# A change to a kernel

A Trainium2 kernel in raw Bass. Each change is traced through the code before it is run; then its result is given, and at the end why.

## The inputs

From the reference program:

~~~python
kernel_name = 'mk_flamingo_gated_d1_seqx_r8_4f330a'
~~~

The reference program's inputs, by name, type and shape:

~~~text
x: float32 [4, 256, 256]
ctx_1024: float32 [4, 64, 128]
mask_BxS2_bf1: bool [4, 64]
g_xattn: float32 [1]
g_ffn: float32 [1]
L0_xattn_Wq: float32 [256, 2048]
L0_xattn_Wk: float32 [128, 1024]
L0_xattn_Wv: float32 [128, 1024]
L0_xattn_Wo: float32 [2048, 256]
L0_ffn_gate_w: float32 [4, 256]
L0_ffn_w1: float32 [4, 512, 256]
L0_ffn_w3: float32 [4, 512, 256]
L0_ffn_w2: float32 [4, 256, 512]
L0_ffn_sw1: float32 [256, 256]
L0_ffn_sw3: float32 [256, 256]
L0_ffn_sw2: float32 [256, 256]
~~~

## The kernel

This version passes the check below. Parts that the changes do not touch are left out, as marked.

~~~python
import math
from contextlib import ExitStack
import concourse.bass as bass
from concourse import mybir
F32 = mybir.dt.float32
F32R = mybir.dt.float32r
BF16 = mybir.dt.bfloat16
I32 = mybir.dt.int32
U32 = mybir.dt.uint32
U8 = mybir.dt.uint8
ALU = mybir.AluOpType
ACT = mybir.ActivationFunctionType
AX = mybir.AxisListType
P = 128
NB, T, D = 4, 256, 256
S, DV = 64, 128
NH, NG, HD = 16, 8, 128
KD = D // P
NT = NB * T // P
TPB = T // P
NE, H, HS = 4, 512, 256
JE, JS = H // P, HS // P
# ... lines 23 to 25 left out
UPC = 2 * KD * P
FFC = UPC + D
REG = 2 * SW * KD
NBLK = 2 * NT + NE - 1
# ... lines 30 to 35 left out
HALVES = [(0, 4), (4, 8)]
GROUPS = [(0, 4), (4, 8)]
FIRST = (2 * 4 * P - NE * (P - 1) + P - 1) // P
def wait(eng, sem, n):
    if isinstance(n, int) and n <= 0:
        return
    eng.wait_ge(sem, n)
def build(nc, x, ctxT_kv0, mask, gates, kvq, wo, gwT, ffn, ident_c, before_c, out):
    with ExitStack() as ctx:
        def sb(name, shape, dt=F32):
            return ctx.enter_context(nc.sbuf_tensor(name, shape, dt))
        def sem(name):
            return ctx.enter_context(nc.semaphore(name))
        reg = sb("reg", [P, 2 * NB * REG], F32R)
        reg_at = nc.sbuf_base - 2 * NB * REG * 4
        def over(name, at, shape, dt):
            return nc.alloc_sbuf_tensor_at(name, shape, dt, offset=reg_at + at * 4)
        x_sb = sb("x_sb", [P, NT * D])
        xT_hi = sb("xT_hi", [P, KD, NT * P], F32R)
        xT_lo = sb("xT_lo", [P, KD, NT * P], F32R)
        PT_hi = sb("PT_hi", [P, NG, P], F32R)
        PT_lo = sb("PT_lo", [P, NG, P], F32R)
        w_hi = sb("w_hi", [P, JS, FFC], F32R)
        w_lo = sb("w_lo", [P, JS, FFC], F32R)
# ... lines 60 to 62 left out
        xn2 = sb("xn2", [P, 2, D])
        ident = sb("ident", [P, P])
        before = sb("before", [P, NE * NE])
# ... lines 66 to 72 left out
        tg = sb("tg", [P, 2])
        gw_sb = sb("gw_sb", [P, KD * NE])
        gw = sb("gw", [P, KD, 2 * NE], F32R)
# ... lines 76 to 91 left out
        logits = sb("logits", [P, NT, NE])
        lmax = sb("lmax", [P, NT])
        lsub = sb("lsub", [P, NT, NE])
# ... lines 95 to 97 left out
        gt = sb("gt", [P, NT, NE * NE])
        eq = sb("eq", [P, NT, NE * NE])
        rank = sb("rank", [P, NT, NE])
# ... lines 101 to 133 left out
        tok = sb("tok", [P, NBLK], U32)
        A_all = reg[:, 0:NB * REG].rearrange("p (b n) -> p b n", b=NB)
        VO_all = reg[:, NB * REG:].rearrange("p (b n) -> p b n", b=NB)
        A_hi = A_all[:, :, 0:2 * SW].rearrange("p b (k n) -> p k b n", k=KD)
        A_lo = A_all[:, :, 2 * SW:].rearrange("p b (k n) -> p k b n", k=KD)
        VO_hi = VO_all[:, :, 0:2 * SW].rearrange("p b (g n) -> p b g n", g=NG)
        VO_lo = VO_all[:, :, 2 * SW:].rearrange("p b (g n) -> p b g n", g=NG)
        WE = JE * FFC
        e_all = reg[:, 0:NE * 2 * WE].rearrange("p (e n) -> p e n", e=NE)
# ... lines 143 to 152 stand in the diff
        selw = sb("selw", [P, NT * NE, 3, NJ], BF16)
# ... lines 154 to 159 stand in the diff
        raw_wo = probs[:, 0, :].rearrange("p (s n) -> p s n", s=2)
        VT = probs[:, 1, 0:2 * NB * S].rearrange("p (s n) -> p s n", s=2)
        ctx_kv0 = probs[:, 1, 2 * NB * S:2 * NB * S + NB * S + 2 * HD]
# ... lines 163 to 165 left out
        mask_f = xn0[:, 0, :]
        first_tile = probs[:, 0, :].rearrange("p (a n) -> p a n", a=2)
        x2d = nc.dram_tensor("x2d", (NT * P, D), F32, kind="Internal").ap()
# ... lines 169 to 178 stand in the diff
        count_ps = [b[:, 64:64 + NE] for b in route_ps]
        tab_ps = bankR[:, 1, 128:128 + NE * 5 * NJ].rearrange("p (e v j) -> p e v j", e=NE, v=5)
        hid_ps = bankR[:, 0, :]
        ctx_ld, x_ld, const_ld = sem("ctx_ld"), sem("x_ld"), sem("const_ld")
        kvq_ld = [sem(f"kvq_ld{i}") for i in range(2)]
        wo_ld = [sem(f"wo_ld{i}") for i in range(2)]
        ffn_ld = [sem(f"ffn_ld{i}") for i in range(RS)]
        prep = sem("prep")
        onerow_ok, tg_ok, made_ok = sem("onerow_ok"), sem("tg_ok"), sem("made_ok")
        gwhi_ok, gwlo_ok = sem("gwhi_ok"), sem("gwlo_ok")
        kv_ps, k_hi, kv_sb = sem("kv_ps"), sem("k_hi"), sem("kv_sb")
        wq_hi, wq_lo = sem("wq_hi"), sem("wq_lo")
        a_ps, a_hi, a_lo = sem("a_ps"), sem("a_hi"), sem("a_lo")
        vo_ps, vo_hi, vo_lo = sem("vo_ps"), sem("vo_hi"), sem("vo_lo")
        st1, mv_ok, bias_ok, vare_ok, rstd_ok = sem("st1"), sem("mv_ok"), sem("bias_ok"), sem("vare_ok"), sem("rstd_ok")
        mrneg_ok, mhalf_ok = sem("mrneg_ok"), sem("mhalf_ok")
        xn_ok, xt_ps, xt_hi, xt_lo = sem("xn_ok"), sem("xt_ps"), sem("xt_hi"), sem("xt_lo")
        sc_half, mx_half, sub_half, exp_half = sem("sc_half"), sem("mx_half"), sem("sub_half"), sem("exp_half")
        sc_ps, mx_ok, sub_ok, exp_ok = sem("sc_ps"), sem("mx_ok"), sem("sub_ok"), sem("exp_ok")
        den_ok, rcp_ok, p_ok = sem("den_ok"), sem("rcp_ok"), sem("p_ok")
        pt_ps, pt_hi, pt_lo = sem("pt_ps"), sem("pt_hi"), sem("pt_lo")
        pv_ps, x1_ok, st2, mv2_ok = sem("pv_ps"), sem("x1_ok"), sem("st2"), sem("mv2_ok")
        vare2_ok, rstd2_ok, mrneg2_ok, xn2_ok = sem("vare2_ok"), sem("rstd2_ok"), sem("mrneg2_ok"), sem("xn2_ok")
        x2_ps, x2_hi, x2_lo = sem("x2_ps"), sem("x2_hi"), sem("x2_lo")
# ... lines 203 to 214 stand in the diff
        u_ps, h_silu, h_gate, h_ps, h_hi, h_lo, y_ps, y_ok, y_add = [sem(n) for n in (
            "u_ps", "h_silu", "h_gate", "h_ps", "h_hi", "h_lo", "y_ps", "y_ok", "y_add")]
        def split3(eng, acc, l_hi, l_lo, r_hi, r_lo, start, stop, **kw):
            eng.matmul(acc, l_hi, r_hi, start=start, stop=False, **kw)
            eng.matmul(acc, l_hi, r_lo, start=False, stop=False, **kw)
            return eng.matmul(acc, l_lo, r_hi, start=False, stop=stop, **kw)
        def by_head(ap):
            return ap.rearrange("p (h s) -> p h s", s=S)
        def xtile(n):
            return x_sb[:, bass.ds(n * D, D)]
        def cols(n):
            return slice(n * P, (n + 1) * P)
# ... lines 227 to 284 left out
        def _(pe):
# ... lines 286 to 295 left out
            def query_side(g, s):
                pe.wait_ge(kv_sb, g + 1)
                pe.wait_ge(wq_lo, g + 1)
                for hh in range(2):
                    wait(pe, a_lo, (g - 1) * 2 + hh + 1)
                    for k in range(KD):
                        c = hh * D + k * P
                        mm = split3(pe, bankQ[:, hh, k * D:(k + 1) * D], w_hi[:, s, c:c + P], w_lo[:, s, c:c + P],
                                    KT_hi[:, s, :], KT_lo[:, s, :], True, True)
                    mm.then_inc(a_ps, 1)
            def output_side(g, s, n):
                pe.wait_ge(wo_ld[s], (n + 1) * 16)
                for pair in range(2):
                    wait(pe, vo_lo, (g - 1) * 2 + pair + 1)
                    for r in range(2):
                        b = pair * 2 + r
                        for hh in range(2):
                            mm = pe.matmul(bankR[hh * S:(hh + 1) * S, pair, r * D:(r + 1) * D], VT[:, s, b * S:(b + 1) * S],
# ... lines 314 to 323 left out
            def turn_x(b):
                pe.wait_ge(xn_ok, (b + 1) * TPB)
                wait(pe, xt_lo, b)
                for par in range(TPB):
                    for k in range(KD):
                        c = (par * KD + k) * P
                        mm = pe.transpose(turn_ps[:, c:c + P], xn0[:, par, k * P:(k + 1) * P], ident[:, :])
                mm.then_inc(xt_ps, 1)
            def scores_half(n, hf):
# ... lines 333 to 336 left out
                for k in range(KD):
                    mm = split3(pe, acc, xT_hi[:, k, cols(n)], xT_lo[:, k, cols(n)],
# ... lines 339 to 346 left out
            def turn_p(n, q):
                if q == 0:
                    pe.wait_ge(p_ok, n + 1)
                for g in range(NG // 2):
                    c = (q * NG // 2 + g) * P
                    mm = pe.transpose(bankR[:, q, g * P:(g + 1) * P], probs[:, n % 2, c:c + P], ident[:, :])
                mm.then_inc(pt_ps, 1)
            def attend(n, q):
# ... lines 355 to 359 left out
                for g in range(q * NG // 2, (q + 1) * NG // 2):
                    mm = split3(pe, pv_acc[n], PT_hi[:, g, :], PT_lo[:, g, :], VO_hi[:, n // TPB, g, :], VO_lo[:, n // TPB, g, :],
                                g == 0, g == NG - 1)
                if q == 1:
                    mm.then_inc(pv_ps, 1)
            def attend_and_turn(n):
                for q in range(2):
                    attend(n, q)
                    if n + 1 < NT:
                        turn_p(n + 1, q)
                    if q == 0 and n >= 2:
# ... lines 371 to 408 stand in the diff
                pe.wait_ge(keep_ok, h + 1)
                if h == 0:
                    pe.wait_ge(made_ok, 2)
# ... lines 412 to 414 left out
                pe.matmul(place_ps[h][:, t0:t1, :], earlier[:, :], keep16[:, t0:t1, :], start=True, stop=False, skip_group_check=True)
                for t in range(t1 - 1):
                    a = max(t + 1, t0)
                    pe.matmul(place_ps[h][:, a:t1, :], ones16[:, :], keep16[:, t, :].unsqueeze(1).to_broadcast([P, t1 - a, NE]),
                              start=False, stop=t == t1 - 2, skip_group_check=True)
                for t in range(t1):
                    mm = pe.matmul(count_ps[h], ones16[:, :], keep16[:, t, :], start=False, stop=t == t1 - 1, skip_group_check=True)
                mm.then_inc(place_done, 1)
            def token_table(h):
                pe.wait_ge(sel_ok, h + 1)
                if h == 0:
                    pe.wait_ge(pt_lo, 2 * NT)
                else:
                    pe.wait_ge(wgt_ok, 1)
                for t in range(GROUPS[h][1]):
                    for e in range(NE):
                        mm = pe.matmul(tab_ps[:, e, 0:2, :], spot[:, t * NE + e, :], sel[:, t * NE + e, :, :],
                                       start=t + e == 0, stop=t == GROUPS[h][1] - 1, skip_group_check=True)
                mm.then_inc(tok_ps, 1)
            def weight_table(h):
# ... lines 435 to 439 left out
                for t in range(GROUPS[h][1]):
                    for e in range(NE):
                        mm = pe.matmul(tab_ps[:, e, 2:5, :], spot[:, t * NE + e, :], selw[:, t * NE + e, :, :],
                                       start=t + e == 0, stop=t == GROUPS[h][1] - 1, skip_group_check=True)
                mm.then_inc(wgt_ps, 1)
            def turn_block(i):
                pe.wait_ge(gx_ld[i % 4], 16 * (i // 4 + 1))
                if i == 0:
                    pe.wait_ge(lg_rd, NT)
                wait(pe, g_lo, i)
                for k in range(KD):
                    mm = pe.transpose(turn_ps[:, k * P:(k + 1) * P], x_blk[:, i % 4, k * P:(k + 1) * P], ident[:, :])
                mm.then_inc(g_ps, 1)
            def expert_of(i):
                if i in (0, FIRST):
                    pe.wait_ge(list_ok, 1 if i == 0 else 2)
                return pe.value_load(exp_of[0:1, i:i + 1], min_val=0, max_val=NE - 1)
            def up_block(i, e, between):
# ... lines 458 to 464 stand in the diff
                    for k in range(KD):
                        o = (mat * KD + k) * P
                        mm = split3(pe, up_ps[i % 2][:, mat, :], gT_hi[:, i % 2, k * P:(k + 1) * P], gT_lo[:, i % 2, k * P:(k + 1) * P],
                                    hi[:, :, o:o + P], lo[:, :, o:o + P], k == 0, k == KD - 1)
                        if mat + k == 0:
                            between()
                    mm.then_inc(u_ps, 1)
            def turn_hidden(i):
                pe.wait_ge(h_gate, i + 1)
                wait(pe, h_lo, i)
                for j in range(JE):
                    mm = pe.transpose(hid_ps[:, j * P:(j + 1) * P], hid_f[:, i % 2, j * P:(j + 1) * P], ident[:, :])
                mm.then_inc(h_ps, 1)
            def down_block(i, e):
# ... lines 479 to 482 left out
                for j in range(JE):
                    o = slice(j * P, (j + 1) * P)
                    mm = split3(pe, y_acc, hT_hi[:, i % 2, o], hT_lo[:, i % 2, o], hi[:, j, UPC:FFC], lo[:, j, UPC:FFC],
# ... lines 486 to 520 left out
            turn_x2(0)
            pe.wait_ge(gwlo_ok, 1)
            for n in range(2, 5):
                scores(n + 3)
                attend_and_turn(n)
                turn_x2(n - 1)
            attend_and_turn(5)
            attend(6, 0)
            turn_x2(4)
# ... lines 530 to 583 stand in the diff
                if i + 1 < NBLK:
# ... lines 585 to 590 stand in the diff
                    weight_table(1)
            turn_hidden(NBLK - 1)
            down_block(NBLK - 1, e[NBLK - 1])
        @block.scalar
        def _(act):
            def split_wq(g, s, n):
                act.wait_ge(kvq_ld[s], (n + 1) * 16)
                wait(act, a_ps, (g - 1) * 2)
                act.copy(w_hi[:, s, 0:2 * D], raw_kvq[:, s, 2 * HD:KVQ]).then_inc(wq_hi, 1)
# ... lines 600 to 622 left out
            def normal_x(b):
                wait(act, xt_ps, b)
                for n in range(b * TPB, (b + 1) * TPB):
                    act.activation(xn0[:, n % TPB, :], xtile(n), ACT.Identity, bias=mrneg[:, n:n + 1],
                                   scale=rstd[:, n:n + 1]).then_inc(xn_ok, 1)
# ... lines 628 to 631 left out
            def exponent(n):
                act.wait_ge(sub_ok, n + 1)
                act.activation(probs[:, n % 2, :], probs[:, n % 2, :], ACT.Exp, scale=SCALE).then_inc(exp_ok, 1)
            def split_p(n, q):
                act.wait_ge(pt_ps, n * 2 + q + 1)
                act.copy(PT_hi[:, q * NG // 2:(q + 1) * NG // 2, :],
                         bankR[:, q, :].rearrange("p (g n) -> p g n", n=P)).then_inc(pt_hi, 1)
            def normal_x2(n):
                act.wait_ge(mrneg2_ok, n + 1)
                if n >= 2:
                    act.wait_ge(x2_ps, n - 1)
                    act.wait_ge(x2_st[n % 2], 16 * (n // 2))
# ... lines 644 to 650 stand in the diff
                if m < JS:
                    act.wait_ge(a_ps, 2 * NG)
                    to = w_hi[:, m, :]
                else:
                    e, j = divmod(m - JS, JE)
                    act.wait_ge(*((sc_ps, 2 * TPB + e * TPB) if e < NE - 1 else (pv_ps, 2 * TPB)))
                    if e == NE - 2:
# ... lines 658 to 685 stand in the diff
                if i in (0, FIRST):
                    act.wait_ge(list_ok, 1 if i == 0 else 2)
                    act.wait_ge(tokt_ok, 1 if i == 0 else 2)
                c = act.value_load(col[0:1, i:i + 1], min_val=0, max_val=(NE * NJ if i < FIRST else NCOL) - 1)
                act.copy(tok[:, i:i + 1], tok_tab[:, bass.ds(c, 1)]).then_inc(tok_ok, 1)
                return c
            def out_block(i, c):
                act.wait_ge(y_ps, i + 1)
                if i in (0, FIRST):
                    act.wait_ge(wgt_ok, 1 if i == 0 else 2)
                wait(act, y_add, 16 * (i - 3))
                act.activation(y_blk[:, i % 4, :], y_acc, ACT.Copy,
                               scale=(wgt_first if i < FIRST else wgt_tab)[:, bass.ds(c, 1)]).then_inc(y_ok, 1)
# ... lines 699 to 741 left out
            for n in range(2, 5):
# ... lines 743 to 746 left out
                normal_x2(n - 1)
                split_w(2 * n + 3)
                split_p(n + 1, 0)
            split_p(5, 1)
            split_x2(3)
            exponent(7)
            split_p(6, 0)
            normal_x2(4)
            split_p(6, 1)
            split_w(12)
            split_p(7, 0)
# ... lines 758 to 809 stand in the diff
        @block.vector
        def _(dve):
            def split_kv(g, s):
                dve.wait_ge(k_hi, g + 1)
                dve.tensor_tensor(KT_lo[:, s, :], bankP[:, s, 0:NB * S], KT_hi[:, s, :].bitcast(F32), ALU.subtract)
                wait(dve, vo_ps, (g - 1) * 2)
                dve.tensor_copy(VT[:, s, :], bankP[:, s, NB * S:]).then_inc(kv_sb, 1)
# ... lines 817 to 868 left out
            def finish_x(h):
                t0, t1 = HALVES[h]
# ... lines 871 to 877 left out
            def split_p(n, q):
                dve.wait_ge(pt_hi, n * 2 + q + 1)
                o = slice(q * NG // 2, (q + 1) * NG // 2)
                dve.tensor_tensor(PT_lo[:, o, :], bankR[:, q, :].rearrange("p (g n) -> p g n", n=P),
                                  PT_hi[:, o, :].bitcast(F32), ALU.subtract).then_inc(pt_lo, 1)
            def add_attention(n):
                dve.wait_ge(pv_ps, n + 1)
                b = n // TPB
                dve.scalar_tensor_tensor(xtile(n), pv_acc[n], tga[:, b:b + 1], xtile(n), ALU.mult, ALU.add).then_inc(x1_ok, 1)
            def statistics(n):
                dve.wait_ge(x1_ok, n + 1)
                dve.bn_stats(stats2[:, n * 6:n * 6 + 6], xtile(n)).then_inc(st2, 1)
            def aggregate(n):
                dve.wait_ge(st2, n + 1)
# ... lines 892 to 944 stand in the diff
                dve.wait_ge(route, k + 1)
                dve.tensor_scalar(slot[:, a:z], place[:, a:z], P - 1, None, ALU.bitwise_and).then_inc(route, 1)
# ... lines 947 to 953 stand in the diff
                a, z = GROUPS[h][0] * NE, GROUPS[h][1] * NE
# ... lines 955 to 968 stand in the diff
                dve.reciprocal(lrcp[:, t0:t1], lsum[:, t0:t1]).then_inc(wpart, 1)
                dve.wait_ge(wpart, k + 2)
                dve.tensor_tensor(lexp[:, t0:t1, :], lexp[:, t0:t1, :], lrcp[:, t0:t1].unsqueeze(2).to_broadcast([P, t1 - t0, NE]),
                                  ALU.mult).then_inc(wpart, 1)
                dve.wait_ge(wpart, k + 3)
                dve.tensor_tensor(comb[:, a:z].rearrange("p (t e) -> p t e", e=NE), lexp[:, t0:t1, :], keep[:, t0:t1, :],
                                  ALU.mult).then_inc(wpart, 1)
                dve.wait_ge(wpart, k + 4)
                dve.tensor_copy(val[:, a:z, 2], comb[:, a:z]).then_inc(wpart, 1)
                dve.wait_ge(wpart, k + 5)
                dve.tensor_tensor(cres[:, a:z], comb[:, a:z], val[:, a:z, 2], ALU.subtract).then_inc(comb_ok, 1)
                dve.wait_ge(comb_ok, h * 3 + 1)
                dve.tensor_copy(val[:, a:z, 3], cres[:, a:z]).then_inc(comb_ok, 1)
                dve.wait_ge(comb_ok, h * 3 + 2)
                dve.tensor_tensor(val[:, a:z, 4], cres[:, a:z], val[:, a:z, 3], ALU.subtract).then_inc(comb_ok, 1)
                dve.wait_ge(comb_ok, h * 3 + 3)
                dve.tensor_tensor(selw[:, a:z, :, :], hit[:, a:z, :].unsqueeze(2).to_broadcast([P, n, 3, NJ]),
                                  val[:, a:z, 2:5].unsqueeze(3).to_broadcast([P, n, 3, NJ]), ALU.mult).then_inc(selw_ok, 1)
            def list_first():
                dve.wait_ge(settled, 1)
                dve.tensor_scalar(nblk[:, :], count_i[:, :], 7, None, ALU.logical_shift_right).then_inc(lists, 1)
                dve.wait_ge(lists, 1)
                dve.tensor_tensor_scan(blk_end[:, 1:], ones4[:, :], nblk[:, :], 0.0, ALU.mult, ALU.add).then_inc(lists, 1)
                dve.wait_ge(lists, 2)
                dve.tensor_scalar(full_end[:, 1:], blk_end[:, 1:], float(FIRST), None, ALU.min).then_inc(lists, 1)
                dve.wait_ge(lists, 3)
                dve.tensor_tensor(taken[:, 0:NE], full_end[:, 1:], full_end[:, 0:NE], ALU.subtract).then_inc(lists, 1)
                dve.tensor_tensor(past[:, 0:FIRST, :], iota_i[:, 0:FIRST].unsqueeze(2).to_broadcast([P, FIRST, NE]),
                                  full_end[:, 1:].unsqueeze(1).to_broadcast([P, FIRST, NE]), ALU.is_ge).then_inc(lists, 1)
                dve.wait_ge(lists, 4)
                dve.tensor_scalar(skip[:, :], taken[:, 0:NE], -1.0, float(NJ), ALU.mult, ALU.add).then_inc(lists, 1)
                dve.tensor_tensor(ahead[:, :], taken[:, 1:], taken[:, 0:NE], ALU.subtract).then_inc(lists, 1)
                list_end(0, FIRST, 0.0, 7)
# ... lines 1002 to 1025 left out
            def read_tokens(h):
                dve.wait_ge(tok_ps, h + 1)
                with nc.allow_low_precision("small whole numbers"):
                    dve.tensor_reduce(tok_tab[:, 0:NE * NJ].rearrange("p (e j) -> p e j", e=NE),
                                      tab_ps[:, :, 0:2, :].rearrange("p e v j -> p e j v"), AX.X, ALU.add).then_inc(tokt_ok, 1)
                dve.wait_ge(tokt_ok, h + 1)
# ... lines 1032 to 1114 left out
            for n in range(2, 6):
# ... lines 1116 to 1120 left out
                aggregate(n - 1)
# ... lines 1122 to 1125 left out
                read_logits(n - 2)
                split_p(n + 1, 0)
            add_attention(5)
            split_p(6, 1)
            statistics(5)
            aggregate(5)
# ... lines 1132 to 1192 stand in the diff
                    read_weights(1)
            split_hidden(NBLK - 1)
        @block.gpsimd
        def _(pool):
            def split_wq(g, s):
                pool.wait_ge(wq_hi, g + 1)
                pool.tensor_tensor(w_lo[:, s, 0:2 * D], raw_kvq[:, s, 2 * HD:KVQ], w_hi[:, s, 0:2 * D].bitcast(F32),
                                   ALU.subtract).then_inc(wq_lo, 1)
            def finish_x(h):
                t0, t1 = HALVES[h]
# ... lines 1203 to 1210 left out
            def scale_x2(n):
# ... lines 1212 to 1216 left out
                pool.tensor_scalar(mrneg2[:, n:n + 1], mv2[:, n * 2:n * 2 + 1], -1.0, rstd2[:, n:n + 1], ALU.mult, ALU.mult).then_inc(mrneg2_ok, 1)
            def split_w(m):
                pool.wait_ge(wf_hi, m + 1)
                if m < JS:
                    lo, hi = w_lo[:, m, :], w_hi[:, m, :]
                else:
                    e, j = divmod(m - JS, JE)
                    lo, hi = (w[:, e, j * FFC:(j + 1) * FFC] for w in (e_lo, e_hi))
                pool.tensor_tensor(lo, raw[:, (m + 2) % RS, :], hi.bitcast(F32), ALU.subtract).then_inc(wf_lo, 1)
            def raise_e(h):
                t0, t1 = GROUPS[h]
# ... lines 1228 to 1236 stand in the diff
                        pool.wait_ge(x2_st[s], 32 if i == 0 else 64)
                pool.wait_ge(tok_ok, i + 1)
                wait(pool, g_ps, i - 3)
                pool.indirect_dma_start(out=x_blk[:, i % 4, :], out_offset=None, in_=x2d[:, :],
                                        in_offset=bass.IndirectOffsetOnAxis(ap=tok[:, i:i + 1], axis=0),
                                        bounds_check=NT * P - 1).then_inc(gx_ld[i % 4], 16)
            def scatter(i):
# ... lines 1244 to 1246 left out
                wait(pool, y_add, 16 * i)
# ... lines 1248 to 1279 left out
            for n in range(2, 5):
                split_w(2 * n + 1)
                scale_x2(n - 1)
                split_w(2 * n + 2)
                normal_p(n + 2)
            split_w(11)
            scale_x2(4)
            normal_p(7)
            split_w(12)
            scale_x2(5)
            split_w(13)
            scale_x2(6)
            split_w(14)
            scale_x2(7)
# ... lines 1294 to 1306 stand in the diff
                    gather(i + FIRST)
def kernel(x, ctx_1024, mask_BxS2_bf1, g_xattn, g_ffn, L0_xattn_Wq, L0_xattn_Wk, L0_xattn_Wv, L0_xattn_Wo,
           L0_ffn_gate_w, L0_ffn_w1, L0_ffn_w3, L0_ffn_w2, L0_ffn_sw1, L0_ffn_sw3, L0_ffn_sw2):
# ... lines 1310 to 1316 left out
    wqT = a(L0_xattn_Wq).reshape(D, NG, 2, HD).transpose(1, 3, 2, 0).reshape(NG, HD, 2 * D)
# ... lines 1318 to 1339 left out
    for name, v in arrays.items():
        v = np.ascontiguousarray(v)
        feed[f"{name}_dram"] = v
        args.append(nc.dram_tensor(f"{name}_dram", v.shape, _mybir.dt.from_np(v.dtype), kind="ExternalInput").ap())
# ... lines 1344 to 1347 left out
~~~

## The check

Each version is built for the chip and then run in the instruction-level simulator with its race detector on. The run must end, and the outputs must be finite and agree with the reference within bounds. A version can fail by a data race, a semaphore race, a deadlock, NaN or inf, wrong values, a read of memory that it has not written, or a refusal by the build. The simulator fills memory that was never written with NaN and refuses most reads of bytes that still belong to an earlier tile. The race detector takes semaphore waits and drains, with what follows from them, as order. Queue order serves between TensorE's matmuls and transposes, except in the row-tile case below; on another engine it does not order a compute instruction's write after an earlier compute instruction's read, whatever the distance. It also counts as data races, when nothing orders them, two engines on one PSUM bank and 32-partition quadrant, reads included; two matmuls from different row tiles of one tiling mode into one bank and quadrant; and two Pool instructions in which different Q7 cores both read or both write the same 16 partitions, the cores being counted from each operand's start partition. A wait on an engine's compute instruction covers its earlier compute instructions. Most reads of SBUF or PSUM bytes last written under another tensor's name are refused, padding included.

## Change 1, to the kernel above

~~~diff
--- before.py
+++ after.py
@@ -143,10 +143,7 @@
         e_hi, e_lo = e_all[:, :, 0:WE], e_all[:, :, WE:]
         SP2, SP3 = (NB + 2) * REG, (NB + 3) * REG
         spot = over("spot", SP2, [P, NT * NE, P], BF16)
-        s_hid = over("s_hid", SP2 + 2048, [P, 2, HS], F32)
-        s_y = over("s_y", SP2 + 2560, [P, 2, D], F32)
-        sT_hi = over("sT_hi", SP2 + 3072, [P, 2, HS], F32R)
-        sT_lo = over("sT_lo", SP2 + 3584, [P, 2, HS], F32R)
+        sT = [over("sT_first", SP3, [P, 2, JS, 4 * P], F32R), over("sT_rest", SP2 + 2048, [P, 2, JS, 4 * P], F32R)]
         hT = over("hT", SP3, [P, 2, 2, H], F32R)
         hT_hi, hT_lo = hT[:, :, 0, :], hT[:, :, 1, :]
         sel = nc.alloc_sbuf_tensor_at("sel", [P, NT * NE, 2, NJ], BF16, offset=bias_at)
@@ -154,6 +151,7 @@
         gT_hi = over("gT_hi", SP3 + 2048, [P, 2, KD * P], F32R)
         gT_lo = over("gT_lo", SP3 + 2560, [P, 2, KD * P], F32R)
         hid_f = over("hid_f", SP3 + 3072, [P, 2, H], F32)
+        s_hid = hid_f
         x_blk = probs[:, 0, :].rearrange("p (s n) -> p s n", s=4)
         y_blk = probs[:, 1, :].rearrange("p (s n) -> p s n", s=4)
         raw_kvq = raw
@@ -169,10 +167,11 @@
         bankP, bankQ, bankR, bankS = [ctx.enter_context(nc.psum_tensor(f"bank{c}", [P, 2, 512], F32)) for c in "PQRS"]
         scores_ps = [bankP, bankQ]
         up_ps = [bankP, bankQ]
-        su_ps = [bankP[:, 0, :], bankP[:, 1, :]]
-        sh_ps, sd_ps = bankQ[:, 0, 0:HS], bankQ[:, 1, 0:D]
+        su_ps = [(bankP[:, 0, :], bankP[:, 1, :]), (bankQ[:, 0, :], bankR[:, 0, :])]
         turn_ps = bankS[:, 0, :]
         y_acc = bankS[:, 1, 0:D]
+        sd_ps = [bankQ[:, 1, 0:D], y_acc]
+        x2t_ps = [bankS[:, int(n == NT - 2), 0:D] for n in range(NT)]
         pv_acc = [{NT - 3: bankP[:, 0, 0:D], NT - 2: bankP[:, 1, 0:D]}.get(n, y_acc) for n in range(NT)]
         route_ps = [bankQ[:, 1, :], bankR[:, 1, :]]
         place_ps = [b[:, 0:NT * NE].rearrange("p (t e) -> p t e", e=NE) for b in route_ps]
@@ -203,12 +202,12 @@
         x2_st = [sem(f"x2_st{i}") for i in range(2)]
         wf_hi, wf_lo = sem("wf_hi"), sem("wf_lo")
         lg_ps, lg_rd = sem("lg_ps"), sem("lg_rd")
+        largest = sem("largest")
         lsub_ok, lexp_ok, keep_ok, place_done = sem("lsub_ok"), sem("lexp_ok"), sem("keep_ok"), sem("place_done")
         lists, route, spot_ok, sel_ok, comb_ok, wpart = sem("lists"), sem("route"), sem("spot_ok"), sem("sel_ok"), sem("comb_ok"), sem("wpart")
         selw_ok, tok_ps, wgt_ps, settled, list_ok = sem("selw_ok"), sem("tok_ps"), sem("wgt_ps"), sem("settled"), sem("list_ok")
         tokt_ok, wgt_ok, tok_ok = sem("tokt_ok"), sem("wgt_ok"), sem("tok_ok")
-        s_up, s_silu, s_gate, s_ps, s_hi, s_lo, s_dn, s_out = [sem(n) for n in (
-            "s_up", "s_silu", "s_gate", "s_ps", "s_hi", "s_lo", "s_dn", "s_out")]
+        s_up, s_silu, s_gate, s_hi, s_lo, s_dn = [sem(n) for n in ("s_up", "s_silu", "s_gate", "s_hi", "s_lo", "s_dn")]
         xf_ok, base_st = sem("xf_ok"), sem("base_st")
         gx_ld = [sem(f"gx_ld{i}") for i in range(4)]
         g_ps, g_hi, g_lo = sem("g_ps"), sem("g_hi"), sem("g_lo")
@@ -371,38 +370,39 @@
                         gate_logits(n - 2)
             def turn_x2(n):
                 pe.wait_ge(xn2_ok, n + 1)
-                wait(pe, lg_rd, n)
+                if n == NT - 2:
+                    pe.wait_ge(x1_ok, NT)
+                else:
+                    wait(pe, lg_rd, min(n, NT - 2))
                 for k in range(KD):
-                    mm = pe.transpose(turn_ps[:, k * P:(k + 1) * P], xn2[:, n % 2, k * P:(k + 1) * P], ident[:, :])
+                    mm = pe.transpose(x2t_ps[n][:, k * P:(k + 1) * P], xn2[:, n % 2, k * P:(k + 1) * P], ident[:, :])
                 mm.then_inc(x2_ps, 1)
             def gate_logits(n):
                 pe.wait_ge(x2_lo, n + 1)
                 for k in range(KD):
                     for i, half in enumerate((xT_hi, xT_lo)):
-                        mm = pe.matmul(turn_ps[:, 0:2 * NE], half[:, k, cols(n)], gw[:, k, :], start=k + i == 0, stop=k + i == KD)
+                        mm = pe.matmul(x2t_ps[n][:, 0:2 * NE], half[:, k, cols(n)], gw[:, k, :], start=k + i == 0, stop=k + i == KD)
                 mm.then_inc(lg_ps, 1)
-            def shared_up(n):
-                pe.wait_ge(x2_lo, n + 1)
-                wait(pe, s_gate, n - 1)
-                mats = "p s (m k n) -> p k m s n"
+            def shared_up(u, mat):
+                hf, j = divmod(u, JS)
+                t = slice(hf * 4 * P, (hf + 1) * 4 * P)
+                pe.wait_ge(x2_lo, 4 * hf + 4)
+                wait(pe, s_gate, u - 1)
                 for k in range(KD):
-                    mm = split3(pe, su_ps[n % 2], xT_hi[:, k, cols(n)], xT_lo[:, k, cols(n)],
-                                w_hi[:, :, 0:UPC].rearrange(mats, m=2, k=KD)[:, k], w_lo[:, :, 0:UPC].rearrange(mats, m=2, k=KD)[:, k],
-                                k == 0, k == KD - 1)
+                    c = slice((mat * KD + k) * P, (mat * KD + k + 1) * P)
+                    mm = split3(pe, su_ps[j][mat], w_hi[:, j, c], w_lo[:, j, c], xT_hi[:, k, t], xT_lo[:, k, t], k == 0, k == KD - 1)
                 mm.then_inc(s_up, 1)
-            def shared_turn(n):
-                pe.wait_ge(s_gate, n + 1)
-                wait(pe, s_lo, n)
+            def shared_down(n):
+                hf = n // 4
+                pe.wait_ge(s_lo, JS * (hf + 1))
+                wait(pe, xf_ok, n - 1)
+                if n == 0:
+                    pe.wait_ge(settled, 1)
+                if n == 1:
+                    pe.wait_ge(lg_rd, NT - 1)
                 for j in range(JS):
-                    mm = pe.transpose(sh_ps[:, j * P:(j + 1) * P], s_hid[:, n % 2, j * P:(j + 1) * P], ident[:, :])
-                mm.then_inc(s_ps, 1)
-            def shared_down(n):
-                pe.wait_ge(s_lo, n + 1)
-                wait(pe, s_out, n)
-                for j in range(JS):
-                    o = slice(j * P, (j + 1) * P)
-                    mm = split3(pe, sd_ps, sT_hi[:, n % 2, o], sT_lo[:, n % 2, o], w_hi[:, j, UPC:FFC], w_lo[:, j, UPC:FFC],
-                                j == 0, j == JS - 1)
+                    mm = split3(pe, sd_ps[n % 2], sT[hf][:, 0, j, cols(n % 4)], sT[hf][:, 1, j, cols(n % 4)],
+                                w_hi[:, j, UPC:FFC], w_lo[:, j, UPC:FFC], j == 0, j == JS - 1)
                 mm.then_inc(s_dn, 1)
             def places(h):
                 t0, t1 = GROUPS[h]
@@ -458,7 +458,7 @@
                 pe.wait_ge(g_lo, i + 1)
                 wait(pe, h_gate, i - 1)
                 if i == 0:
-                    pe.wait_ge(s_gate, NT)
+                    pe.wait_ge(s_gate, 2 * JS)
                 hi = e_hi[:, bass.ds(e, 1), :].rearrange("p a (j c) -> p (a j) c", c=FFC)
                 lo = e_lo[:, bass.ds(e, 1), :].rearrange("p a (j c) -> p (a j) c", c=FFC)
                 for mat in range(2):
@@ -530,54 +530,43 @@
             turn_p(7, 0)
             attend(6, 1)
             turn_p(7, 1)
+            gate_logits(4)
             attend(7, 0)
-            gate_logits(4)
+            turn_x2(5)
             attend(7, 1)
-            turn_x2(5)
             pe.wait_ge(wf_lo, JS)
-            pe.wait_ge(x1_ok, NT - 2)
-            shared_up(0)
+            pe.wait_ge(x1_ok, NT - 1)
+            shared_up(0, 0)
             places(0)
+            shared_up(0, 1)
             gate_logits(5)
-            pe.wait_ge(x1_ok, NT - 1)
-            shared_up(1)
             turn_x2(6)
-            shared_turn(0)
-            shared_up(2)
+            pe.wait_ge(pt_lo, 2 * NT)
+            shared_up(1, 0)
+            turn_x2(7)
+            shared_up(1, 1)
             gate_logits(6)
-            shared_turn(1)
-            pe.wait_ge(settled, 1)
-            shared_down(0)
-            shared_up(3)
-            turn_x2(7)
-            shared_turn(2)
-            shared_down(1)
+            shared_up(2, 0)
+            shared_up(2, 1)
             gate_logits(7)
             token_table(0)
-            shared_up(4)
-            shared_turn(3)
+            shared_down(0)
+            shared_down(1)
+            shared_up(3, 0)
+            shared_up(3, 1)
             shared_down(2)
-            shared_up(5)
-            shared_turn(4)
             shared_down(3)
-            shared_up(6)
-            shared_turn(5)
+            e = [expert_of(0)]
             shared_down(4)
-            shared_up(7)
-            shared_turn(6)
             shared_down(5)
-            e = [expert_of(0)]
+            shared_down(6)
             turn_block(0)
-            shared_turn(7)
-            shared_down(6)
             pe.wait_ge(wf_lo, NM)
             for i in range(NBLK):
                 if i + 1 < NBLK:
                     turn_block(i + 1)
                 if i == 1:
-                    pe.wait_ge(s_out, NT)
-                if i == 2:
-                    token_table(1)
+                    pe.wait_ge(xf_ok, NT)
                 up_block(i, e[i], lambda: turn_hidden(i - 1) if i > 0 else shared_down(7))
                 if i == 0:
                     places(1)
@@ -585,6 +574,8 @@
                     e.append(expert_of(i + 1))
                 if i == 1:
                     weight_table(0)
+                if i == 2:
+                    token_table(1)
                 if i > 0:
                     down_block(i - 1, e[i - 1])
                 if i == 5:
@@ -644,7 +635,7 @@
                 act.activation(xn2[:, n % 2, :], xtile(n), ACT.Identity, bias=mrneg2[:, n:n + 1], scale=rstd2[:, n:n + 1]).then_inc(xn2_ok, 1)
             def split_x2(n):
                 act.wait_ge(x2_ps, n + 1)
-                act.copy(xT_hi[:, :, cols(n)], turn_ps[:, 0:D].rearrange("p (k n) -> p k n", k=KD)).then_inc(x2_hi, 1)
+                act.copy(xT_hi[:, :, cols(n)], x2t_ps[n].rearrange("p (k n) -> p k n", k=KD)).then_inc(x2_hi, 1)
             def split_w(m):
                 s = (m + 2) % RS
                 act.wait_ge(ffn_ld[s], (m // RS + 1) * 16)
@@ -658,28 +649,29 @@
                         act.wait_ge(pv_ps, TPB)
                     to = e_hi[:, e, j * FFC:(j + 1) * FFC]
                 act.copy(to, raw[:, s, :]).then_inc(wf_hi, 1)
-            def shared_silu(n):
-                act.wait_ge(s_up, n + 1)
-                wait(act, s_ps, n - 1)
-                act.activation(s_hid[:, n % 2, :], su_ps[n % 2][:, 0:HS], ACT.Silu).then_inc(s_silu, 1)
-            def shared_split(n):
-                act.wait_ge(s_ps, n + 1)
-                wait(act, s_dn, n - 1)
-                act.copy(sT_hi[:, n % 2, :], sh_ps).then_inc(s_hi, 1)
-            def shared_out(n):
-                act.wait_ge(s_dn, n + 1)
-                wait(act, xf_ok, n - 1)
-                act.activation(s_y[:, n % 2, :], sd_ps, ACT.Copy, scale=tg[:, 1:2]).then_inc(s_out, 1)
+            def shared_silu(u):
+                act.wait_ge(s_up, 2 * u + 1)
+                if u == 0:
+                    act.wait_ge(pv_ps, NT)
+                wait(act, s_lo, u - 1)
+                act.activation(s_hid[:, u % 2, :], su_ps[u % JS][0], ACT.Silu).then_inc(s_silu, 1)
+            def shared_split(u):
+                act.wait_ge(s_gate, u + 1)
+                act.copy(sT[u // JS][:, 0, u % JS, :], s_hid[:, u % 2, :]).then_inc(s_hi, 1)
             def split_block(i):
                 act.wait_ge(g_ps, i + 1)
                 wait(act, u_ps, 2 * (i - 1))
                 act.copy(gT_hi[:, i % 2, :], turn_ps[:, 0:D]).then_inc(g_hi, 1)
             def silu_block(i):
                 act.wait_ge(u_ps, 2 * i + 1)
+                if i == 0:
+                    act.wait_ge(s_lo, 2 * JS)
                 wait(act, h_ps, i - 1)
                 act.activation(hid_f[:, i % 2, :], up_ps[i % 2][:, 0, :], ACT.Silu).then_inc(h_silu, 1)
             def split_hidden(i):
                 act.wait_ge(h_ps, i + 1)
+                if i == 0:
+                    act.wait_ge(s_dn, NT)
                 wait(act, y_ps, i - 1)
                 act.copy(hT_hi[:, i % 2, :], hid_ps).then_inc(h_hi, 1)
             def tokens_of(i):
@@ -758,52 +750,46 @@
             split_x2(4)
             split_w(13)
             split_p(7, 1)
+            normal_x2(5)
+            split_w(14)
+            split_x2(5)
             act.wait_ge(lsub_ok, 1)
             t1 = GROUPS[0][1]
             act.activation(lexp[:, 0:t1, :], lsub[:, 0:t1, :], ACT.Exp).then_inc(lexp_ok, 1)
             act.activation(warm[:, :], mhalf[:, 0:1], ACT.Silu)
-            normal_x2(5)
-            split_w(14)
-            split_x2(5)
+            normal_x2(6)
             shared_silu(0)
             split_w(15)
-            normal_x2(6)
-            shared_silu(1)
+            split_w(16)
+            normal_x2(7)
             split_x2(6)
             shared_split(0)
-            normal_x2(7)
+            split_x2(7)
+            shared_silu(1)
+            split_w(17)
+            shared_split(1)
             shared_silu(2)
-            shared_split(1)
-            split_w(16)
-            shared_out(0)
+            shared_split(2)
+            c = [tokens_of(0)]
             shared_silu(3)
-            split_x2(7)
-            shared_split(2)
-            split_w(17)
-            c = []
-            for n in range(4, NT):
-                shared_out(n - 3)
-                shared_silu(n)
-                shared_split(n - 1)
-                for i in range(max(2 * n - 9, 0), min(2 * n - 7, FIRST)):
-                    c.append(tokens_of(i))
-            shared_out(NT - 3)
+            c.append(tokens_of(1))
+            shared_split(3)
+            for i in range(2, FIRST - 1):
+                c.append(tokens_of(i))
             split_block(0)
-            shared_split(NT - 1)
-            shared_out(NT - 2)
+            c.append(tokens_of(FIRST - 1))
             for i in range(NBLK):
                 if i + 1 < NBLK:
                     split_block(i + 1)
                 if i > 0:
                     split_hidden(i - 1)
-                if i > 1 and i + FIRST - 1 - (i == 2) < NBLK:
-                    c.append(tokens_of(i + FIRST - 1 - (i == 2)))
-                if i == 0:
-                    shared_out(NT - 1)
+                if i > 2 and i + FIRST - 1 < NBLK:
+                    c.append(tokens_of(i + FIRST - 1))
                 silu_block(i)
                 if i > 0:
                     out_block(i - 1, c[i - 1])
                 if i == 2:
+                    c.append(tokens_of(FIRST))
                     c.append(tokens_of(FIRST + 1))
             split_hidden(NBLK - 1)
             out_block(NBLK - 1, c[NBLK - 1])
@@ -892,53 +878,62 @@
                 dve.bn_aggr(mv2[:, n * 2:n * 2 + 2], stats2[:, n * 6:n * 6 + 6]).then_inc(mv2_ok, 1)
             def split_x2(n):
                 dve.wait_ge(x2_hi, n + 1)
-                dve.tensor_tensor(xT_lo[:, :, cols(n)], turn_ps[:, 0:D].rearrange("p (k n) -> p k n", k=KD),
+                dve.tensor_tensor(xT_lo[:, :, cols(n)], x2t_ps[n].rearrange("p (k n) -> p k n", k=KD),
                                   xT_hi[:, :, cols(n)].bitcast(F32), ALU.subtract).then_inc(x2_lo, 1)
             def read_logits(n):
                 dve.wait_ge(lg_ps, n + 1)
-                dve.tensor_reduce(logits[:, n, :], turn_ps[:, 0:2 * NE].rearrange("p (i e) -> p e i", i=2), AX.X, ALU.add).then_inc(lg_rd, 1)
-            def shared_gate(n):
-                dve.wait_ge(s_silu, n + 1)
-                dve.tensor_tensor(s_hid[:, n % 2, :], su_ps[n % 2][:, HS:2 * HS], s_hid[:, n % 2, :], ALU.mult).then_inc(s_gate, 1)
-            def shared_split(n):
-                dve.wait_ge(s_hi, n + 1)
-                dve.tensor_tensor(sT_lo[:, n % 2, :], sh_ps, sT_hi[:, n % 2, :].bitcast(F32), ALU.subtract).then_inc(s_lo, 1)
+                dve.tensor_reduce(logits[:, n, :], x2t_ps[n][:, 0:2 * NE].rearrange("p (i e) -> p e i", i=2), AX.X, ALU.add).then_inc(lg_rd, 1)
+            def shared_gate(u):
+                dve.wait_ge(s_silu, u + 1)
+                dve.wait_ge(s_up, 2 * u + 2)
+                dve.tensor_tensor(s_hid[:, u % 2, :], su_ps[u % JS][1], s_hid[:, u % 2, :], ALU.mult).then_inc(s_gate, 1)
+            def shared_split(u):
+                dve.wait_ge(s_hi, u + 1)
+                dve.tensor_tensor(sT[u // JS][:, 1, u % JS, :], s_hid[:, u % 2, :],
+                                  sT[u // JS][:, 0, u % JS, :].bitcast(F32), ALU.subtract).then_inc(s_lo, 1)
+            def add_shared(n):
+                dve.wait_ge(s_dn, n + 1)
+                dve.scalar_tensor_tensor(xtile(n), sd_ps[n % 2], tg[:, 1:2], xtile(n), ALU.mult, ALU.add).then_inc(xf_ok, 1)
+            def below_largest(h):
+                t0, t1 = GROUPS[h]
+                lg = logits[:, t0:t1, :]
+                dve.wait_ge(lg_rd, t1)
+                dve.tensor_reduce(lmax[:, t0:t1], lg, AX.X, ALU.max).then_inc(largest, 1)
+                dve.wait_ge(largest, h + 1)
+                dve.tensor_tensor(lsub[:, t0:t1, :], lg, lmax[:, t0:t1].unsqueeze(2).to_broadcast([P, t1 - t0, NE]),
+                                  ALU.subtract).then_inc(lsub_ok, 1)
             def choose(h):
                 t0, t1 = GROUPS[h]
-                k, nt = h * 10, t1 - t0
+                k, nt = h * 9, t1 - t0
                 lg = logits[:, t0:t1, :]
                 def pairs(ap):
                     return ap[:, t0:t1, :].rearrange("p t (e j) -> p t e j", e=NE)
                 dve.wait_ge(lg_rd, t1)
                 dve.wait_ge(made_ok, 2)
-                dve.tensor_reduce(lmax[:, t0:t1], lg, AX.X, ALU.max).then_inc(route, 1)
                 dve.tensor_tensor(pairs(gt), lg.unsqueeze(2).to_broadcast([P, nt, NE, NE]),
                                   lg.unsqueeze(3).to_broadcast([P, nt, NE, NE]), ALU.is_gt).then_inc(route, 1)
                 dve.tensor_tensor(pairs(eq), lg.unsqueeze(2).to_broadcast([P, nt, NE, NE]),
                                   lg.unsqueeze(3).to_broadcast([P, nt, NE, NE]), ALU.is_equal).then_inc(route, 1)
-                dve.wait_ge(route, k + 1)
-                dve.tensor_tensor(lsub[:, t0:t1, :], lg, lmax[:, t0:t1].unsqueeze(2).to_broadcast([P, nt, NE]),
-                                  ALU.subtract).then_inc(lsub_ok, 1)
-                dve.wait_ge(route, k + 3)
+                dve.wait_ge(route, k + 2)
                 dve.tensor_tensor(eq[:, t0:t1, :], eq[:, t0:t1, :], before[:, :].unsqueeze(1).to_broadcast([P, nt, NE * NE]),
                                   ALU.mult).then_inc(route, 1)
+                dve.wait_ge(route, k + 3)
+                dve.tensor_tensor(gt[:, t0:t1, :], gt[:, t0:t1, :], eq[:, t0:t1, :], ALU.add).then_inc(route, 1)
                 dve.wait_ge(route, k + 4)
-                dve.tensor_tensor(gt[:, t0:t1, :], gt[:, t0:t1, :], eq[:, t0:t1, :], ALU.add).then_inc(route, 1)
+                dve.tensor_reduce(rank[:, t0:t1, :], pairs(gt), AX.X, ALU.add).then_inc(route, 1)
                 dve.wait_ge(route, k + 5)
-                dve.tensor_reduce(rank[:, t0:t1, :], pairs(gt), AX.X, ALU.add).then_inc(route, 1)
-                dve.wait_ge(route, k + 6)
                 dve.tensor_scalar(keep16[:, t0:t1, :], rank[:, t0:t1, :], 2.0, None, ALU.is_lt).then_inc(keep_ok, 1)
                 dve.tensor_scalar(rest[:, t0:t1, :], rank[:, t0:t1, :], 2.0, None, ALU.is_ge).then_inc(wpart, 1)
                 dve.tensor_scalar(keep[:, t0:t1, :], rank[:, t0:t1, :], 2.0, tg[:, 1:2], ALU.is_lt, ALU.mult).then_inc(wpart, 1)
-                dve.wait_ge(wpart, h * 8 + 1)
+                dve.wait_ge(wpart, h * 3 + 1)
                 dve.tensor_tensor(rest[:, t0:t1, :], rest[:, t0:t1, :], from_end[:, t0:t1].unsqueeze(2).to_broadcast([P, nt, NE]),
                                   ALU.mult).then_inc(wpart, 1)
             def settle(h):
                 t0, t1 = GROUPS[h]
                 a, z = t0 * NE, t1 * NE
-                k = h * 10 + 6
+                k = h * 9 + 5
                 dve.wait_ge(place_done, h + 1)
-                dve.wait_ge(wpart, h * 8 + 3)
+                dve.wait_ge(wpart, h * 3 + 3)
                 dve.tensor_tensor(place[:, a:z].rearrange("p (t e) -> p t e", e=NE), place_ps[h][:, t0:t1, :], rest[:, t0:t1, :],
                                   ALU.add).then_inc(route, 1)
                 dve.tensor_scalar(count_i[:, :], count_ps[h], float(h * (P - 1)), None, ALU.add).then_inc(settled, 1)
@@ -947,7 +942,7 @@
                 dve.tensor_scalar(blk[:, a:z], place[:, a:z], 7, None, ALU.logical_shift_right).then_inc(route, 1)
             def spots(h, t0, t1):
                 a, z = t0 * NE, t1 * NE
-                dve.wait_ge(route, h * 10 + 9)
+                dve.wait_ge(route, h * 9 + 8)
                 dve.tensor_tensor(spot[:, a:z, :], iota_j[:, :].unsqueeze(1).to_broadcast([P, z - a, P]),
                                   slot[:, a:z].unsqueeze(2).to_broadcast([P, z - a, P]), ALU.is_equal).then_inc(spot_ok, 1)
             def select(h):
@@ -955,14 +950,14 @@
                 n = z - a
                 dve.tensor_tensor(hit[:, a:z, :], iota_j[:, 0:NJ].unsqueeze(1).to_broadcast([P, n, NJ]),
                                   blk[:, a:z].unsqueeze(2).to_broadcast([P, n, NJ]), ALU.is_equal).then_inc(route, 1)
-                dve.wait_ge(route, h * 10 + 10)
+                dve.wait_ge(route, h * 9 + 9)
                 dve.wait_ge(spot_ok, 2 * h + 2)
                 dve.tensor_tensor(sel[:, a:z, :, :], hit[:, a:z, :].unsqueeze(2).to_broadcast([P, n, 2, NJ]),
                                   val[:, a:z, 0:2].unsqueeze(3).to_broadcast([P, n, 2, NJ]), ALU.mult).then_inc(sel_ok, 1)
             def weigh(h):
                 t0, t1 = GROUPS[h]
                 a, z = t0 * NE, t1 * NE
-                n, k = z - a, h * 8 + 3
+                n, k = z - a, h * 5 + 6
                 dve.wait_ge(lexp_ok, h + 1)
                 dve.tensor_reduce(lsum[:, t0:t1], lexp[:, t0:t1, :], AX.X, ALU.add).then_inc(wpart, 1)
                 dve.wait_ge(wpart, k + 1)
@@ -1132,61 +1127,61 @@
             split_p(7, 0)
             split_x2(4)
             add_attention(6)
+            statistics(6)
             split_p(7, 1)
+            aggregate(6)
+            read_logits(4)
+            below_largest(0)
             choose(0)
-            read_logits(4)
-            statistics(6)
-            aggregate(6)
-            settle(0)
             split_x2(5)
             add_attention(7)
             statistics(7)
             aggregate(7)
-            shared_gate(0)
+            settle(0)
             spots(0, 0, 2)
             read_logits(5)
+            shared_gate(0)
+            split_x2(6)
+            spots(0, 2, 4)
+            split_x2(7)
+            shared_split(0)
             shared_gate(1)
-            split_x2(6)
-            shared_split(0)
-            spots(0, 2, 4)
             read_logits(6)
+            select(0)
+            shared_split(1)
+            list_first()
             shared_gate(2)
-            shared_split(1)
-            select(0)
-            shared_gate(3)
-            split_x2(7)
-            shared_split(2)
-            list_first()
             read_logits(7)
             read_tokens(0)
-            shared_gate(4)
+            add_shared(0)
+            shared_split(2)
+            add_shared(1)
+            below_largest(1)
+            shared_gate(3)
+            add_shared(2)
             shared_split(3)
-            shared_gate(5)
-            shared_split(4)
-            weigh(0)
-            shared_gate(6)
-            shared_split(5)
-            shared_gate(7)
-            shared_split(6)
+            for n in range(3, 7):
+                add_shared(n)
             split_block(0)
-            shared_split(7)
+            add_shared(7)
             choose(1)
             for i in range(NBLK):
                 if i + 1 < NBLK:
                     split_block(i + 1)
-                if i == 2:
-                    read_tokens(1)
                 if i > 0:
                     split_hidden(i - 1)
                 gate_block(i)
                 if i == 0:
                     settle(1)
+                    weigh(0)
                     spots(1, 4, 6)
-                    spots(1, 6, 8)
                 if i == 1:
                     read_weights(0)
+                    spots(1, 6, 8)
                     select(1)
                     list_rest()
+                if i == 2:
+                    read_tokens(1)
                 if i == 4:
                     weigh(1)
                 if i == 5:
@@ -1228,9 +1223,6 @@
                 pool.wait_ge(lsub_ok, h + 1)
                 pool.tensor_tensor(lexp[:, t0:t1, :], euler[:, t0 * NE:t1 * NE].rearrange("p (t e) -> p t e", e=NE),
                                    lsub[:, t0:t1, :], ALU.pow).then_inc(lexp_ok, 1)
-            def add_shared(n):
-                pool.wait_ge(s_out, n + 1)
-                pool.tensor_tensor(xtile(n), xtile(n), s_y[:, n % 2, :], ALU.add).then_inc(xf_ok, 1)
             def gather(i):
                 if i in (0, FIRST):
                     for s in range(2):
@@ -1294,13 +1286,10 @@
             split_w(15)
             split_w(16)
             split_w(17)
-            add_shared(0)
-            for n in range(1, 6):
-                add_shared(n)
-                gather(n - 1)
-            add_shared(6)
-            add_shared(7)
+            for i in range(FIRST - 1):
+                gather(i)
             raise_e(1)
+            gather(FIRST - 1)
             for i in range(NBLK):
                 scatter(i)
                 if i + FIRST < NBLK:
~~~

### Trace

1. Hunks in order.
- Overlays: `s_hid`, `s_y`, `sT_hi`, `sT_lo` go; `sT_first` at SP3, `sT_rest` at SP2+2048, `s_hid = hid_f`.
- PSUM: `su_ps` is P0/P1 and Q0/R0; `sd_ps` is Q1 and S1; `x2t_ps` is S0, but S1 for n=6.
- Semaphores: `largest` added; `s_ps`, `s_out` dropped.
- PE: transposed shared up by unit u=0..3 and mat; shared turn removed; order changed; `token_table(1)` moved.
- ACT: silu and split per unit, `shared_out` removed, order changed.
- DVE: `add_shared` arrives, `below_largest` split from `choose`, route and wpart recounted, `weigh(0)` later.
- Pool: `add_shared` removed, `raise_e(1)` between gathers.

2. Overlay sizes. `VO_hi` spreads 2*SW over 8 groups of D=256, so SW=1024 and REG=4096. `spot` takes 32*128 bf16, 2048 words, SP2..+2048. `sT_rest` is 2*2*512=2048 words, filling SP2+2048..4096. `sT_first` takes SP3..+2048, exactly the bytes of `hT`; gT takes 2048..3072, `hid_f` 3072..4096. `e_all` ends at 4*2*3072=24576=SP2. Among the overlays from SP2 on, only `sT_first`/`hT` and the older VO share bytes.

3. Can `s_hid` or `sT` overwrite VO still being read? Unit 0's silu has `act.wait_ge(pv_ps, NT)`, after attend(7,1). DVE's sT writes follow `s_hi`. Closed. `hT`: `split_hidden(0)` has `act.wait_ge(s_dn, NT)`, so all shared downs have read sT; the DVE part follows `h_hi`. `hid_f`: `silu_block(0)` waits `s_lo` 4, DVE's last read, itself after ACT's `s_hi` 4. Each read finds bytes written under its own name.

4. Operands. The up matmul takes stationary `w_hi[:, j, c]` [128,128], moving xT [128,512], out one 2 KiB bank: hidden by token, as the Trainium skill's `lhsT.T @ rhs` gives. Column (mat*KD+k)*P matches the old `(m k n)` layout. Down takes `sT[hf][:,0,j,cols(n%4)]` [hidden, 128 tokens] against [hidden, 256]. Shapes and meaning agree. `add_shared` has one PSUM tensor input, legal on VectorE.

5. Unit counts. u=0: `s_up` 1 and 2; silu waits 1, gate waits 2. u=2: PE waits `x2_lo` 8 and `s_gate` 1, so P0/P1 were consumed; silu waits `s_lo` 1. u=3: `s_gate` 2, silu `s_up` 7, gate 8. `shared_down(3)` waits `s_lo` 2, `shared_down(4)` `s_lo` 4. All consistent.

6. Banks P, Q, R. P0/P1 held attention 5 and 6; `pe.wait_ge(x1_ok, NT - 1)` is 7 adds, so both are read. Q0/R0: `pe.wait_ge(pt_lo, 2 * NT)` precedes shared_up(1,0), covering the last splits out of R0 and, through them, scores(7). Q1: places(0) then `shared_down(0)` behind `settled` 1, whose settle instruction follows the place read on DVE. `up_block(1)` on Q follows `xf_ok` NT. `hid_ps` on R0 comes after `s_gate` 4. No collision found.

7. Bank S. turn_x2(6) goes to S1 where attention 7 sat: `x1_ok` NT. turn_x2(7) to S0 waits `lg_rd` min(7,6)=6, logits 5 read. shared_down(1) into S1 waits `lg_rd` 7, logits 6 read. shared_down(3) waits `xf_ok` 2, after add_shared(1). shared_down(7) waits 6. `down_block(0)` comes after `xf_ok` 8. turn_block(0) on S0 waits `lg_rd` 8. Ordered throughout.

8. Does `add_shared` write x while `normal_x2` reads it? `s_dn` comes after PE passed turn_x2(7), hence `xn2_ok` 8. DVE's own statistics reads are covered by aggregate's `st2` waits. That write is safe.

9. Recounts. Route per group: gt 1, eq 2, product 3, sum 4, rank 5, place 6, slot 7, blk 8, hit 9; waits k+2..k+5, 9h+8, 9h+9 match. Wpart: choose(0) 1-3, choose(1) 4-6, weigh(0) 7-11 with k=6, weigh(1) 12-16 with k=11; settle waits 3 and 6. They agree with the new order, as choose(1) precedes weigh(0).

10. `lexp_ok`: ACT raises it for group 0, Pool for group 1, and `weigh(0)` now waits for 1 after both may run. Can Pool's increment meet it? `raise_e(1)` follows gather(3), which waits `tok_ok` 4; ACT's tokens come after its Exp on the same engine, and a wait on an engine's compute instruction covers its earlier compute instructions. Pool's increment is therefore second, and no semaphore race arises.

11. Bank R1. choose(1) follows read_tokens(0), so `keep_ok` 2 keeps places(1) off that read. weight_table(0)'s waits are left out; if it waits `selw_ok` 1, that now follows settle(1). token_table(1) waits `wgt_ok` 1 and `sel_ok` 2. read_tokens(1) overwrites `tok_tab` after gate_block(2), so ACT's tokens_of(0..4) are done.

12. Deadlock walk, middle. PE: shared_up(0,0), places(0), shared_up(0,1), gate_logits(5), turn_x2(6), shared_up(1,0), turn_x2(7). DVE reaches settle(0), read_logits(5), gate(0), giving `lg_rd` 6. ACT does silu(0), normal_x2(7), split_x2(6), split(0), split_x2(7); each need is earlier elsewhere. DVE split_x2(7), gate(1), read_logits(6) meet PE gate_logits(6). Then gate(2), read_logits(7), read_tokens(0) release ACT's tokens_of(0), then silu(3), then gate(3). add_shared(2) waits for shared_down(2) after shared_up(3,1), already fed.

13. Tail walk. FIRST is 643//128=5, NBLK 19. add_shared(7) needs shared_down(7), inside up_block(0), whose `g_lo` 1 comes from split_block(0), earlier on DVE. raise_e(1) needs only below_largest(1), issued before shared_gate(3). gather(4) waits `g_ps` 1, from turn_block(0). Lists: c gets 0..4, then 5 and 6 at i=2, 7 at i=3, 18 at i=14; none missing. tokens_of(5) follows out_block(1), fed by down_block(1) after token_table(1). weigh(0) after settle(1) feeds weight_table(0) at PE i=1, before out_block(0). No cycle.

14. ACT now runs split_w(16) before normal_x2(7). The Pool side serves split_w(15) after scale_x2(7), which needs only aggregate(7). The load and store queue's order is left out, so that one interaction cannot be closed from print.

15. Weighing: no fault stands on printed lines. The riskiest new access is `hT` over `sT_first`, closed by `act.wait_ge(s_dn, NT)`; next is the two-engine `lexp_ok`, closed by `tok_ok`. Residual risk lies in the unseen sync queue. The forecast is a pass.

Verdict before the run: it passes the check (chance of passing: 80 in 100).

### Result

The version passed the check. It also gave the right result on a Trainium2 chip.

## Why change 1 passed

A near version deadlocked:

~~~text
DeadlockException: Deadlock detected!
simulate(): machine quiescent with 5 timeline(s) still parked — deadlock:
  Core 0: DVE waits for ACT, ACT waits for DVE.
  The program has branches, so an instruction said to be still to come may never run.
  Core 0: DVE is stuck at I-5449 (EventSemaphore, just before kernel.py:1036): h_silu (Sem205) is 2 and must be >= 3. ACT I-4380 (Activation, kernel.py:670) would add 1, but comes 6 instructions after I-4365, where ACT is stuck; 16 more instructions would add to it.
[cut]
~~~

From that version to this one:

~~~diff
--- before.py
+++ after.py
@@ -784,10 +784,11 @@
                 if i > 0:
                     split_hidden(i - 1)
-                if i > 1 and i + FIRST - 1 - (i == 2) < NBLK:
-                    c.append(tokens_of(i + FIRST - 1 - (i == 2)))
+                if i > 2 and i + FIRST - 1 < NBLK:
+                    c.append(tokens_of(i + FIRST - 1))
                 silu_block(i)
                 if i > 0:
                     out_block(i - 1, c[i - 1])
                 if i == 2:
+                    c.append(tokens_of(FIRST))
                     c.append(tokens_of(FIRST + 1))
             split_hidden(NBLK - 1)
~~~

The easiest break was the hand-off of the second token list in trip i=2. DVE now runs `read_tokens(1)` after `gate_block(2)`, which needs `silu_block(2)` from ACT. `tokens_of(FIRST)`, block 5, waits for `tokt_ok` 2, which `read_tokens(1)` raises. ACT must therefore issue `silu_block(2)` before those tokens. It does: `c.append(tokens_of(FIRST))` stands in the `if i == 2:` after `silu_block(i)` and `out_block(1)`. The latter is fed by `down_block(1)`, after `token_table(1)` on PE.

The near version kept `i + FIRST - 1 - (i == 2)`, which is 5 at i=2, ahead of `silu_block(2)`. DVE stopped with `h_silu` at 2 of 3, so blocks 0 and 1 had passed and `silu_block(2)` had not. ACT I-4380 lies 6 instructions after the stuck I-4365, likely the `tokt_ok` wait, which the cut message does not name.

The kernel before change 1 had that early call too. There `read_tokens(1)` preceded `gate_block(2)` on DVE, and `token_table(1)` preceded `up_block(2)` on PE. The rule comes from the code and the message: each engine takes its waits in order, so neither DVE nor ACT could move on.

The trace in hindsight. The forecast was right. Step 13 decided it: "tokens_of(5) follows out_block(1), fed by down_block(1) after token_table(1)". It gave the working order, but did not spell out that `gate_block(2)` needs `silu_block(2)` before `read_tokens(1)`, the cycle the near version ran into.

The recounts hold: FIRST 5, NBLK 19, REG 4096, route 9 per group, wpart up to 16.

Step 11 left `weight_table(0)`'s waits open and step 14 the load and store queue; both rest on left-out lines. The pass shows that neither stopped or spoiled this run.

To carry over. When a producer is moved behind an instruction that waits on another engine, check that the other engine issues what that instruction needs before its own wait for the producer, in the same loop trip.
